# A change to a kernel

A Trainium2 kernel in Tile. Each change is traced through the code before it is run; then its result is given, and at the end why.

## The kernel

This version passes the check below. Parts that the changes do not touch are left out, as marked.

~~~python
from contextlib import ExitStack
import concourse.bass as bass
import concourse.tile as tile
from concourse import bass_isa, mybir
from concourse.masks import make_identity
from concourse._compat import with_exitstack
F32 = mybir.dt.float32
BF16 = mybir.dt.bfloat16
AF = mybir.ActivationFunctionType
ALU = mybir.AluOpType
AX = mybir.AxisListType
PSUM = bass.MemoryType.PSUM
DRAM = bass.MemoryType.DRAM
C = 128
HW = 28
T = HW * HW
HT = T // 2
MAGIC = 12582912.0
BN_EPS = 1e-5
VEC = dict(
    gamma1=1, beta1=1, gamma2=1, beta2=1,
    att_gamma=1, bq=1, bk=1,
    norm_w=1, norm_b=1, cwA=4, cbA=1, bdtA=1, DA=1, cwB=4, cbB=1, bdtB=1, DB=1, scale=1, Alog=30,
    cbT=2, DT=2, gn_gamma=1, gn_beta=1,
# ... lines 25 to 31 left out
def columns(widths):
    at, out = 0, {}
    for name, w in widths.items():
        out[name] = (at, at + w)
        at += w
    return out, at
VEC_AT, NVEC = columns(VEC)
PK3_AT, NPK3 = columns(PK3)
PK4_AT, NPK4 = columns(PK4)
TOK_AT = columns(PK4 | PK4_TOK)[0]
def halves(ap):
    return ap.rearrange("p (h x) -> p h x", h=2)
@with_exitstack
def tile_kernel(ctx: ExitStack, tc: tile.TileContext, x, w1t, w2t, m2t, vecs, pk3, pk4, out):
    nc = tc.nc
    NB = x.shape[0]
    cpool = ctx.enter_context(tc.tile_pool(name="cpool", bufs=1))
    dram = ctx.enter_context(tc.tile_pool(name="dram", bufs=1, space=DRAM))
    vec = cpool.tile([C, NVEC], F32, name="vec")
    nc.sync.dma_start(vec, vecs)
    def v(name, i=0, p=C):
        a = VEC_AT[name][0] + i
        return vec[:p, a : a + 1]
    ident = cpool.tile([C, C], F32, name="ident")
    make_identity(nc, ident)
    eps = cpool.tile([C, 1], F32, name="eps")
    nc.vector.memset(eps, BN_EPS)
    x2d = [dram.tile([C, T], F32, name=f"x2d{b}") for b in range(NB)]
    utd = [dram.tile([C, 2, T], F32, name=f"utd{b}") for b in range(NB)]
    ztd = [dram.tile([C, 2, T], F32, name=f"ztd{b}") for b in range(NB)]
    c2d, s2, b2x15 = conv_block(tc, cpool, dram, x, w1t, w2t, m2t, v, eps)
    tables = Tables(tc)
# ... lines 64 to 66 left out
def bn_affine(nc, pool, stats, gamma, beta, unit, eps, name):
    mv = pool.tile([C, 2], F32, name=f"mv{name}")
    nc.vector.bn_aggr(mv, stats.rearrange("p n s -> p (n s)"))
    std = pool.tile([C, 1], F32, name=f"std{name}")
    nc.scalar.activation(std, mv[:, 1:2], AF.Sqrt, bias=eps, scale=unit * unit)
    rstd = pool.tile([C, 1], F32, name=f"rstd{name}")
    nc.vector.reciprocal(rstd, std)
    s = pool.tile([C, 1], F32, name=f"s{name}")
    nc.vector.tensor_scalar(s, rstd, gamma, unit, ALU.mult, ALU.mult)
    ms = pool.tile([C, 1], F32, name=f"ms{name}")
    nc.vector.tensor_mul(ms, mv[:, 0:1], s)
    b15 = pool.tile([C, 1], F32, name=f"b15{name}")
# ... lines 79 to 83 left out
    taps = [(0, 0)] + [(dy, dx) for dy in (-1, 0, 1) for dx in (-1, 0, 1) if (dy, dx) != (0, 0)]
    for half in range(2):
        acc = ps[:, half, :HT].rearrange("p (h w) -> p h w", w=HW)
# ... lines 87 to 97 left out
def conv_block(tc, cpool, dram, x, w1t, w2t, m2t, v, eps):
    nc = tc.nc
    NB = x.shape[0]
    GRP = 2
    c1d = [dram.tile([C, GRP, T], F32, name=f"c1d{b}") for b in range(NB // GRP)]
    c2d = [dram.tile([C, T], F32, name=f"c2d{b}") for b in range(NB)]
    with ExitStack() as ctx:
        wp = ctx.enter_context(tc.tile_pool(name="wq", bufs=1))
        big = ctx.enter_context(tc.tile_pool(name="cv", bufs=3))
        ps = ctx.enter_context(tc.tile_pool(name="cvps", bufs=4, space=PSUM))
        def quantised(name, src, mask, dtype):
            w = wp.tile([C, 9 * C], F32, name="w", tag="wtmp", bufs=2)
            nc.sync.dma_start(w, src)
            if mask is not None:
                m = wp.tile([C, 9 * C], F32, name="m", tag="wtmp2")
                nc.sync.dma_start(m, mask)
                nc.vector.scalar_tensor_tensor(w, m, 0.5, w, ALU.is_gt, ALU.mult)
            t = wp.tile([C, 9 * C], F32, name="t", tag="wtmp3", bufs=2)
            nc.scalar.activation(t, w, AF.Tanh)
            mx = wp.tile([C, 1], F32, name=f"mx{name}")
            nc.vector.tensor_reduce(mx, t, AX.X, ALU.max, apply_absolute_value=True)
            mxa = wp.tile([C, 1], F32, name=f"mxa{name}")
            nc.gpsimd.partition_all_reduce(mxa, mx, C, bass_isa.ReduceOp.max)
            r = wp.tile([C, 1], F32, name=f"r{name}")
            nc.vector.tensor_scalar(r, mxa, 2.0, None, ALU.mult)
            nc.vector.reciprocal(r, r)
            nc.vector.tensor_scalar(t, t, r, 0.5, ALU.mult, ALU.add)
            nc.vector.tensor_scalar(t, t, 15.0, MAGIC, ALU.mult, ALU.add)
            nc.vector.tensor_scalar(t, t, MAGIC, 2.0, ALU.subtract, ALU.mult)
            q = wp.tile([C, 9, C], dtype, name=f"q{name}")
            nc.vector.tensor_scalar(q.rearrange("p k c -> p (k c)"), t, 15.0, None, ALU.subtract)
            return q
        q1 = quantised("1", w1t, None, F32)
        q2 = quantised("2", w2t, m2t, BF16)
        st1 = wp.tile([C, NB * 2, 6], F32, name="st1")
        for g in range(NB // GRP):
            xt = big.tile([C, GRP, T], F32, name="xt")
            nc.sync.dma_start(xt, x[g * GRP : (g + 1) * GRP].rearrange("b c t -> c b t"))
            raw = big.tile([C, GRP, T], F32, name="raw")
            for k in range(GRP):
                acc = ps.tile([C, 2, 512], F32, name="acc")
                conv3x3(nc, acc, q1, xt[:, k, :])
                nc.scalar.copy(halves(raw[:, k, :]), acc[:, :, :HT])
                for h in range(2):
                    nc.vector.bn_stats(st1[:, (g * GRP + k) * 2 + h, :], raw[:, k, h * HT : (h + 1) * HT])
            nc.sync.dma_start(c1d[g], raw)
        s1, b1x15 = bn_affine(nc, wp, st1, v("gamma1"), v("beta1"), 1.0 / 15.0, eps, "1")
        s1x15 = wp.tile([C, 1], F32, name="s1x15")
        nc.vector.tensor_scalar(s1x15, s1, 15.0, None, ALU.mult)
        st2 = wp.tile([C, NB * 2, 6], F32, name="st2")
        for g in range(NB // GRP):
            ld = big.tile([C, GRP, T], F32, name="xt")
            nc.sync.dma_start(ld, c1d[g])
            act = big.tile([C, GRP, T], F32, name="act")
            nc.scalar.activation(act, ld, AF.Relu, bias=b1x15, scale=s1x15)
            nc.vector.tensor_scalar(act, act, 15.0, MAGIC, ALU.min, ALU.add)
            qa = big.tile([C, GRP, T], BF16, name="qa")
            nc.vector.tensor_scalar(qa, act, MAGIC, None, ALU.subtract)
            for k in range(GRP):
                acc = ps.tile([C, 2, 512], F32, name="acc")
                conv3x3(nc, acc, q2, qa[:, k, :])
                raw = big.tile([C, T], F32, name="raw2")
                nc.scalar.copy(halves(raw), acc[:, :, :HT])
                for h in range(2):
                    nc.vector.bn_stats(st2[:, (g * GRP + k) * 2 + h, :], raw[:, h * HT : (h + 1) * HT])
                nc.sync.dma_start(c2d[g * GRP + k], raw)
        s2, b2x15 = bn_affine(nc, cpool, st2, v("gamma2"), v("beta2"), 1.0 / 225.0, eps, "2")
    return c2d, s2, b2x15
class Tables:
    def __init__(self, tc):
        self.tc, self.load, self.since = tc, None, []
    def behind(self, ins, others):
        for o in others:
            self.tc.add_manual_dep(
                ins.ins, o.ins.name,
                mybir.DependencyInfo(mybir.DependencyClass.NoSync, mybir.DependencyReason.DATA), reason="table",
            )
    def act(self, *args, **kw):
        ins = self.tc.nc.scalar.activation(*args, **kw)
        if args[2] in (AF.Exp, AF.Ln, AF.Silu):
            if self.load is not None:
                self.behind(ins, [self.load])
            self.since.append(ins)
    def use(self, name):
        ins = self.tc.nc.scalar.preload_act_table_set(name)
        self.behind(ins, self.since or ([] if self.load is None else [self.load]))
        self.load, self.since = ins, []
EXP_LN = "natural_log_exp_and_others"
SILU = "silu_and_others"
def attention_and_mamba(tc, tables, x, c2d, s2, b2x15, x2d, utd, ztd, pk3, pk4, vec, v, ident, eps):
    nc = tc.nc
    act = tables.act
    NB = x.shape[0]
    NT, TP = 7, 112
    NQ, NG = 5, 6
    QT, ET = T // 4, T // 8
    dram = tc.tile_pool(name="dram3", bufs=2, space=DRAM)
    with ExitStack() as ctx:
        dram = ctx.enter_context(dram)
        wp = ctx.enter_context(tc.tile_pool(name="w3", bufs=1))
        pk = wp.tile([C, NPK3], F32, name="pk")
        nc.sync.dma_start(pk, pk3[:, :NPK3])
        def w(name, a=0, b=None, p=C):
            lo, hi = PK3_AT[name]
            return pk[:p, lo + a : (hi if b is None else lo + b)]
        mean_w = wp.tile([C, C], F32, name="mean_w")
        nc.vector.memset(mean_w, 1.0 / C)
        wxc = wp.tile([C, 256], F32, name="wxc")
        wz = wp.tile([C, 256], F32, name="wz")
        nc.sync.dma_start(wz, pk4[:, TOK_AT["Wz"][0] : TOK_AT["Wz"][1]])
        taps = wp.tile([C, 4, 160], F32, name="taps")
        winz = wp.tile([C, 160], F32, name="winz")
        nc.vector.tensor_scalar(winz, w("WinT", 160), v("norm_w"), None, ALU.mult)
        bias = wp.tile([C, 2, 5], F32, name="bias")
        with tc.tile_pool(name="w3t", bufs=1) as tp, tc.tile_pool(name="w3p", bufs=1, space=PSUM) as pp:
            tmp2 = tp.tile([C, 256], F32, name="tmp2")
            nc.sync.dma_start(wxc, pk4[:, TOK_AT["P1"][0] : TOK_AT["P1"][1]])
            nc.sync.dma_start(tmp2, pk4[:, TOK_AT["P2"][0] : TOK_AT["P2"][1]])
            nc.vector.tensor_mul(wxc, wxc, tmp2)
            cwr = tp.tile([C, 4, 160], F32, name="cwr")
            nc.sync.dma_start(cwr.rearrange("p k d -> p (k d)"), pk3[:, NPK3:])
            winx = tp.tile([C, 160], F32, name="winx")
            nc.vector.tensor_scalar(winx, w("WinT", 0, 160), v("norm_w"), None, ALU.mult)
            nc.vector.tensor_tensor(taps, cwr, winx.unsqueeze(1).broadcast_to([C, 4, 160]), ALU.mult)
            inb_ps = pp.tile([C, 512], F32, name="inb_ps")
            inb = tp.tile([C, 4], F32, name="inb")
            for i, at in enumerate((0, 160)):
                nc.tensor.matmul(
                    inb_ps[:, i : i + 1], lhsT=w("WinT", at, at + C), rhs=v("norm_b"), start=True, stop=True
                )
                nc.vector.tensor_copy(inb[:, i : i + 1], inb_ps[:, i : i + 1])
            for i, at in enumerate((128, 288)):
                for j in range(4):
                    nc.tensor.matmul(
                        inb_ps[32 * j : 32 * j + 32, 2 + i : 3 + i], lhsT=w("WinT", at, at + 32), rhs=v("norm_b"),
                        start=True, stop=True,
                    )
                nc.vector.tensor_copy(inb[:, 2 + i : 3 + i], inb_ps[:, 2 + i : 3 + i])
            sums = tp.tile([C, 2, 4], F32, name="sums")
            for i, part in enumerate("AB"):
                nc.vector.tensor_copy(sums[:, i, 0:1], v(f"cw{part}", 0))
                for k in range(1, 4):
                    nc.vector.tensor_add(sums[:, i, k : k + 1], sums[:, i, k - 1 : k], v(f"cw{part}", k))
                nc.vector.tensor_scalar(sums[:, i], sums[:, i], inb[:, 2 * i : 2 * i + 1], None, ALU.mult)
                nc.vector.tensor_add(bias[:, i, 0:1], sums[:, i, 3:4], v(f"cb{part}"))
                nc.vector.tensor_copy(bias[:, i, 1:2], inb[:, 2 * i + 1 : 2 * i + 2])
                for t in range(3):
                    nc.vector.tensor_scalar(
                        bias[:, i, 2 + t : 3 + t], sums[:, i, 2 - t : 3 - t], -1.0, None, ALU.mult
                    )
        p2 = ctx.enter_context(tc.tile_pool(name="p3", bufs=2))
        p1 = ctx.enter_context(tc.tile_pool(name="p3b", bufs=1))
        st = ctx.enter_context(tc.tile_pool(name="st3", bufs=3))
        pss = ctx.enter_context(tc.tile_pool(name="pss3", bufs=2, space=PSUM))
        psh = ctx.enter_context(tc.tile_pool(name="psh3", bufs=1, space=PSUM))
        psy = ctx.enter_context(tc.tile_pool(name="psy3", bufs=1, space=PSUM))
        def side_psum(p=C):
            return pss.tile([C, 2, 512], F32, name="side")[:p]
        def product(dst, terms):
            for h in range(2):
                for i, (lhsT, rhs) in enumerate(terms):
                    nc.tensor.matmul(
                        dst[:, h, :HT], lhsT=lhsT, rhs=rhs[:, h * HT : (h + 1) * HT],
                        start=(i == 0), stop=(i == len(terms) - 1),
                    )
        def quarters(dst, terms):
            for i, (lhsT, rhs) in enumerate(terms):
                for j in range(4):
                    nc.tensor.matmul(
                        dst[32 * j : 32 * j + 32], lhsT=lhsT, rhs=rhs[:, j * QT : (j + 1) * QT],
                        start=(i == 0), stop=(i == len(terms) - 1),
                    )
        def product_q(dst, a, lhsT4, rhs4):
            for h in range(2):
                nc.tensor.matmul(
                    dst[:, h, :HT], lhsT=a[0], rhs=a[1][:, h * HT : (h + 1) * HT], start=True, stop=False
                )
                for k in range(2):
                    nc.tensor.matmul(
                        dst[:, h, k * QT : (k + 1) * QT], lhsT=lhsT4(2 * h + k), rhs=rhs4, start=False, stop=(k == 1)
                    )
        A = wp.tile([C, NG * NQ], F32, name="A")
        a0 = VEC_AT["Alog"][0]
        act(A, vec[:, a0 : a0 + NG * NQ], AF.Exp)
        nc.vector.tensor_scalar(A, A, -1.0, None, ALU.mult)
        fold = wp.tile([C, 32], F32, name="fold")
        for r in range(4):
            nc.vector.tensor_copy(fold[32 * r : 32 * r + 32, :], ident[32 * r : 32 * r + 32, 32 * r : 32 * r + 32])
        def tmp(name, n=T):
            return p2.tile([C, n], F32, name=name, tag="tmp", bufs=7)
        def small(name):
            return p2.tile([C, QT], F32, name=name, tag="small", bufs=6)
        def before(b):
            raw = tmp("raw")
            nc.sync.dma_start(raw, c2d[b])
            idn = tmp("idn")
            nc.sync.dma_start(idn, x[b])
            nc.vector.scalar_tensor_tensor(raw, raw, s2, idn, ALU.mult, ALU.add)
            act(raw, raw, AF.Relu, bias=b2x15, scale=15.0)
            nc.vector.tensor_scalar(raw, raw, 15.0, MAGIC, ALU.min, ALU.add)
            x0 = p1.tile([C, T], F32, name="x0")
            nc.vector.tensor_scalar(x0, raw, MAGIC, 1.0 / 15.0, ALU.subtract, ALU.mult)
            qk = []
            for name, bq in (("WqT", "bq"), ("WkT", "bk")):
                acc = side_psum(16)
                product(acc, [(w(name), x0)])
                t = p1.tile([16, T], F32, name=name)
                act(halves(t), acc[:, :, :HT], AF.Identity, bias=v(bq, p=16))
                qk.append(t)
                yield
            qt, kt = qk
            vt_ps = side_psum(TP)
            for j in range(NT):
                nc.tensor.matmul(
                    vt_ps[:, j // 4, (j % 4) * C : (j % 4 + 1) * C],
                    lhsT=x0[:, j * TP : (j + 1) * TP], rhs=w("WvT"), start=True, stop=True,
                )
            vt = p1.tile([TP, NT, C], F32, name="vt")
            for h, n in ((0, 4), (1, 3)):
                nc.vector.tensor_tensor(
                    vt[:, 4 * h : 4 * h + n, :],
                    vt_ps[:, h, : n * C].rearrange("p (j c) -> p j c", c=C),
                    w("bv", p=TP).unsqueeze(1).broadcast_to([TP, n, C]),
                    ALU.add,
                )
            yield
            x1 = p2.tile([C, T], F32, name="x1", bufs=3)
            for i in range(NT):
                sc = side_psum(TP)
                product(sc, [(qt[:, i * TP : (i + 1) * TP], kt)])
                nmax = p2.tile([TP, 1], F32, name="nmax")
                nc.vector.tensor_reduce(nmax, sc[:, :, :HT], AX.XY, ALU.max, negate=True)
                e = p2.tile([TP, T], F32, name="e")
                den = p2.tile([TP, 1], F32, name="den")
                act(halves(e), sc[:, :, :HT], AF.Exp, bias=nmax, accum_out=den)
                rden = p2.tile([TP, 1], F32, name="rden")
                nc.vector.reciprocal(rden, den)
                diag = p2.tile([TP, TP], F32, name="diag")
                nc.vector.tensor_scalar(diag, ident[:TP, :TP], rden, None, ALU.mult)
                yield
                tr = side_psum(TP)
                for j in range(NT):
                    nc.tensor.matmul(
                        tr[:, j // 4, (j % 4) * TP : (j % 4 + 1) * TP],
                        lhsT=e[:, j * TP : (j + 1) * TP], rhs=diag, start=True, stop=True,
                    )
                et = p2.tile([TP, NT, TP], F32, name="et")
                for h, n in ((0, 4), (1, 3)):
                    act(
                        et[:, 4 * h : 4 * h + n, :],
                        tr[:, h, : n * TP].rearrange("p (j c) -> p j c", c=TP), AF.Copy,
                    )
                yield
                av = side_psum()[:, 0, :TP]
                for j in range(NT):
                    nc.tensor.matmul(av, lhsT=vt[:, j, :], rhs=et[:, j, :], start=(j == 0), stop=(j == NT - 1))
                cols = slice(i * TP, (i + 1) * TP)
                nc.vector.scalar_tensor_tensor(x1[:, cols], av, v("att_gamma"), x0[:, cols], ALU.mult, ALU.add)
            yield
            s = tmp("s")
            swapped = x1.rearrange("p (h w) -> p w h", w=HW)
            s_wh = s.rearrange("p (w h) -> p w h", h=HW)
            act(s[0:32], x1[0:32], AF.Copy)
            act(s[32:64], x1[32:64, ::-1], AF.Copy)
            act(s_wh[64:96], swapped[64:96], AF.Copy)
            act(s_wh[96:128], swapped[96:128, ::-1, ::-1], AF.Copy)
            acc = side_psum()
            product(acc, [(mean_w, s)])
            nc.vector.tensor_sub(halves(s), halves(s), acc[:, :, :HT])
            yield
            sq = tmp("sq")
            act(sq, s, AF.Square)
            acc = side_psum()
            product(acc, [(mean_w, sq)])
            act(halves(sq), acc[:, :, :HT], AF.Ln, bias=eps)
            act(sq, sq, AF.Exp, scale=-0.5)
            xn = tmp("xn", T + 3)
            nc.gpsimd.memset(xn[:, 0:3], 0.0)
            nc.gpsimd.tensor_tensor(xn[:, 3:], s, sq, ALU.mult)
            yield
            shifted = [xn[:, k : k + T] for k in range(4)]
            uA_ps = side_psum()
            product(uA_ps, [(taps[:, k, :C], shifted[k]) for k in range(4)])
            nc.vector.tensor_add(uA_ps[:, 0, 0:3], uA_ps[:, 0, 0:3], bias[:, 0, 2:5])
            uB_ps = side_psum()
            quarters(uB_ps[:, 0, :QT], [(taps[:, k, C:], shifted[k]) for k in range(4)])
            quarters(uB_ps[:, 1, :QT], [(winz[:, C:], shifted[3])])
            nc.vector.tensor_add(uB_ps[:32, 0, 0:3], uB_ps[:32, 0, 0:3], bias[:32, 1, 2:5])
            yield
            tables.use(SILU)
            uA = p2.tile([C, T], F32, name="uA")
            act(halves(uA), uA_ps[:, :, :HT], AF.Silu, bias=bias[:, 0, 0:1])
            zA_ps = side_psum()
            product(zA_ps, [(winz[:, :C], shifted[3])])
            uB = p2.tile([C, QT], F32, name="uB")
            act(uB, uB_ps[:, 0, :QT], AF.Silu, bias=bias[:, 1, 0:1])
            zB = p2.tile([C, QT], F32, name="zB")
            act(zB, uB_ps[:, 1, :QT], AF.Silu, bias=bias[:, 1, 1:2])
            zA = p2.tile([C, T], F32, name="zA")
            act(halves(zA), zA_ps[:, :, :HT], AF.Silu, bias=bias[:, 0, 1:2])
            tables.use(EXP_LN)
            yield
            acc = side_psum(56)
            product_q(acc, (w("WxA"), uA), lambda j: w("WxB", j * 56, (j + 1) * 56), uB)
            dbc = p1.tile([56, T], F32, name="dbc")
            act(halves(dbc), acc[:, :, :HT], AF.Copy)
            bcd = dram.tile([48, T], F32, name="bcd")
            nc.sync.dma_start(bcd, dbc[8:56])
            dt = dbc[:8]
            yield
            dud = dram.tile([2, 160, T], F32, name="dud")
            for i, part in enumerate("AB"):
                acc = side_psum()
                new, u = (tmp, uA) if i == 0 else (small, uB)
                if i == 0:
                    product(acc, [(w("WdtT", 0, C, 8), dt)])
                    acc, shape = acc[:, :, :HT], halves
                else:
                    quarters(acc[:, 0, :QT], [(w("WdtT", C, 160, 8), dt)])
                    acc, shape = acc[:, 0, :QT], lambda m: m
                b_dt = v(f"bdt{part}")
                ab = new("ab")
                act(shape(ab), acc, AF.Abs, bias=b_dt)
                pos = new("pos")
                nc.vector.tensor_scalar(shape(pos), acc, b_dt, 0.0, ALU.add, ALU.max)
                act(ab, ab, AF.Exp, scale=-1.0)
                w1 = new("w1")
                nc.vector.tensor_scalar(w1, ab, 1.0, None, ALU.add)
                nc.vector.scalar_tensor_tensor(ab, w1, 1.0, ab, ALU.subtract, ALU.subtract)
                act(w1, w1, AF.Ln)
                nc.gpsimd.tensor_tensor(pos, pos, ab, ALU.subtract)
                nc.gpsimd.tensor_tensor(pos, w1, pos, ALU.add)
                nc.gpsimd.tensor_tensor(ab, pos, u, ALU.mult)
                for m, src in enumerate((pos, ab)):
                    if i == 0:
                        nc.sync.dma_start(dud[m, :C], src)
                    else:
                        for j in range(4):
                            nc.sync.dma_start(
                                dud[m, C:, j * QT : (j + 1) * QT], src[32 * j : 32 * j + 32, :]
                            )
                yield
            return x1, (uA, uB), (zA, zB), bcd, dud
        def spread(tile, src):
            for r in range(4):
                nc.sync.dma_start(tile[32 * r : 32 * r + 32], src(r))
        def rows_bc(bcd, g):
            out = []
            for k, name in enumerate("BC"):
                t = p2.tile([C, T], F32, name=f"{name}r", bufs=2)
                n = 24 * k + 4 * g
                spread(t, lambda r: bcd[n + r : n + r + 1, :].broadcast_to([32, T]))
                out.append(t)
            return out
        def rows_d(dud, q):
            out = []
            for k, name in enumerate(("dr", "ur")):
                t = p2.tile([C, T], F32, name=name, bufs=NQ + 1)
                spread(t, lambda r: dud[k, 32 * q : 32 * q + 32, :])
                out.append(t)
            return out
        def scan(given, run):
            _, us, _, bcd, dud = given
            y = psy.tile([C, 2, 512], F32, name="y")
            d_rows = []
            bc_rows = [rows_bc(bcd, 0)]
            for q in range(NQ):
                d_rows.append(rows_d(dud, q))
            for g in range(NG):
                if g + 1 < NG:
                    bc_rows.append(rows_bc(bcd, g + 1))
                Bg, Cg = bc_rows[g]
                hs = []
                for q in range(NQ):
                    delta, du = d_rows[q]
                    k = g * NQ + q
                    h = st.tile([C, T], F32, name="h", bufs=7)
                    nc.gpsimd.tensor_tensor(h, du, Bg, ALU.mult)
                    if q in (2, 4):
                        a = psh.tile([C, 1024], F32, name="ah")[:, :T]
                        state = a
                    else:
                        a = st.tile([C, T], F32, name="a")
                        state = h if q % 2 else psh.tile([C, 1024], F32, name="ah")[:, :T]
                    act(a, delta, AF.Exp, scale=A[:, k : k + 1])
                    nc.vector.tensor_tensor_scan(state, a, h, 0.0, ALU.mult, ALU.add)
                    run(2)
                    (nc.gpsimd if q % 2 else nc.vector).tensor_tensor(h, state, Cg, ALU.mult)
                    hs.append(h)
                first, last = g == 0, g == NG - 1
                for hf in range(2):
                    for q in range(4):
                        nc.tensor.matmul(
                            y[32 * q : 32 * q + 32, hf, :HT], lhsT=fold, rhs=hs[q][:, hf * HT : (hf + 1) * HT],
                            start=first, stop=False, skip_group_check=True,
                        )
                for hf in range(2):
                    for j in range(4):
                        at = j * QT + hf * ET
                        nc.tensor.matmul(
                            y[32 * j : 32 * j + 32, hf, HT : HT + ET], lhsT=fold, rhs=hs[4][:, at : at + ET],
                            start=False, stop=last, skip_group_check=True,
                        )
            yA = p1.tile([C, T], F32, name="yA")
            nc.vector.scalar_tensor_tensor(halves(yA), halves(us[0]), v("DA"), y[:, :, :HT], ALU.mult, ALU.add)
            yB = p1.tile([C, QT], F32, name="yB")
            nc.vector.scalar_tensor_tensor(
                halves(yB), halves(us[1]), v("DB"), y[:, :, HT : HT + ET], ALU.mult, ALU.add
            )
            return yA, yB
        def after(b, given, ys):
            x1, _, zs = given[:3]
            for yo, z in zip(ys, zs):
                nc.gpsimd.tensor_tensor(yo, yo, z, ALU.mult)
            acc = side_psum()
            product_q(acc, (w("WoutA"), ys[0]), lambda j: w("WoutB", j * C, (j + 1) * C), ys[1])
            r = p1.tile([C, T], F32, name="r")
            r_hw = r.rearrange("p (h w) -> p w h", w=HW)
            back = r[:, ::-1]
            back_hw = r_hw[:, ::-1, ::-1]
            act(halves(r[0:32]), acc[0:32, :, :HT], AF.Copy)
            for h in range(2):
                act(back[32:64, h * HT : (h + 1) * HT], acc[32:64, h, :HT], AF.Copy)
                half = acc[:, h, :HT].rearrange("p (w h) -> p w h", h=HW)
                act(r_hw[64:96, h * 14 : (h + 1) * 14], half[64:96], AF.Copy)
                nc.vector.tensor_copy(back_hw[96:128, h * 14 : (h + 1) * 14], half[96:128])
            yield
            acc = side_psum()
            product(acc, [(w("fwT"), r)])
            x2 = p1.tile([C, T], F32, name="x2")
            nc.vector.scalar_tensor_tensor(halves(x2), acc[:, :, :HT], v("scale"), halves(x1), ALU.mult, ALU.add)
            nc.sync.dma_start(x2d[b], x2)
            yield
            for k, (dst, weight, bt) in enumerate(((utd, wxc, "cbT"), (ztd, wz, None))):
                accs = []
                for dh in range(2):
                    acc = side_psum()
                    product(acc, [(weight[:, dh * C : (dh + 1) * C], x2)])
                    accs.append(acc)
                if k == 0:
                    tables.use(SILU)
                for dh in range(2):
                    tok = tmp("tok")
                    act(halves(tok), accs[dh][:, :, :HT], AF.Silu, **(dict(bias=v(bt, dh)) if bt else {}))
                    nc.sync.dma_start(dst[b][:, dh, :], tok)
            tables.use(EXP_LN)
            yield
        given = {}
        def begin(b):
            given[b] = yield from before(b)
        def beside(b, ys):
            if b > 0:
                yield from after(b - 1, given.pop(b - 1), ys)
            if b + 1 < NB:
                yield from begin(b + 1)
        for _ in begin(0):
            pass
        ys = None
        for b in range(NB):
            steps = beside(b, ys)
            def run(n):
                for _ in range(n):
                    next(steps, None)
            ys = scan(given[b], run)
            for _ in steps:
                pass
        for _ in after(NB - 1, given.pop(NB - 1), ys):
            pass
def token_mamba(tc, tables, x2d, utd, ztd, pk4, v, ident, eps, out, NB):
    nc = tc.nc
    NPIX = NB * T
    G = 14
    NGRP = NPIX // (G * C)
    PX = G * C
    NS, ND, NK, DB = 16, 16, 8, 4
    NBLK = ND // DB
    F = DB * NS * G
    DG = DB * G
    chunks = [(g, min(4, G - g)) for g in range(0, G, 4)]
    dram = tc.tile_pool(name="dram4", bufs=1, space=DRAM)
    with ExitStack() as ctx:
        dram = ctx.enter_context(dram)
        wp = ctx.enter_context(tc.tile_pool(name="w4", bufs=1))
        A = wp.tile([C, 512], F32, name="A")
        pk = wp.tile([C, NPK4], F32, name="pk")
        nc.sync.dma_start(pk, pk4[:, :NPK4])
        ap = ctx.enter_context(tc.tile_pool(name="a4", bufs=2))
        p2 = ctx.enter_context(tc.tile_pool(name="p4", bufs=2))
        p1 = ctx.enter_context(tc.tile_pool(name="p4b", bufs=1))
        db = ctx.enter_context(tc.tile_pool(name="db4", bufs=5))
        cp = ctx.enter_context(tc.tile_pool(name="c4", bufs=4))
        xrp = ctx.enter_context(tc.tile_pool(name="xr4", bufs=4))
        ps = ctx.enter_context(tc.tile_pool(name="ps4", bufs=3, space=PSUM))
        psd = ctx.enter_context(tc.tile_pool(name="psd4", bufs=1, space=PSUM))
        psh = ctx.enter_context(tc.tile_pool(name="psh4", bufs=1, space=PSUM))
        psy = ctx.enter_context(tc.tile_pool(name="psy4", bufs=2, space=PSUM))
        def w(name, a=0, b=None):
            lo, hi = PK4_AT[name]
            return pk[:, lo + a : (hi if b is None else lo + b)]
        grp = wp.tile([C, C], F32, name="grp")
        nc.vector.memset(grp, 0.0)
        for i in range(4):
            nc.vector.memset(grp[32 * i : 32 * i + 32, 32 * i : 32 * i + 32], 1.0 / 32.0)
        ygd = [dram.tile([C, PX], F32, name=f"ygd{i}") for i in range(2)]
        act = tables.act
        act(A, w("Alog"), AF.Exp)
        nc.vector.tensor_scalar(A, A, -1.0, None, ALU.mult)
        def bank():
            return ps.tile([C, 512], F32, name="bank")
        xr = {}
        def finish_image(b):
            xo = xr.pop(b)
            stats = p2.tile([C, 2, 6], F32, name="stats")
            for h in range(2):
                nc.vector.bn_stats(stats[:, h, :], xo[:, h * HT : (h + 1) * HT])
            mv = p2.tile([C, 2], F32, name="mv")
            nc.vector.bn_aggr(mv, stats.rearrange("p n s -> p (n s)"))
            acc = bank()
            nc.tensor.matmul(acc[:, 0:1], lhsT=grp, rhs=mv[:, 0:1], start=True, stop=True)
            sm = p2.tile([C, 8], F32, name="sm", bufs=4)
            nc.vector.tensor_copy(sm[:, 0:1], acc[:, 0:1])
            nc.vector.tensor_sub(sm[:, 1:2], mv[:, 0:1], sm[:, 0:1])
            nc.vector.scalar_tensor_tensor(sm[:, 2:3], sm[:, 1:2], sm[:, 1:2], mv[:, 1:2], ALU.mult, ALU.add)
            acc2 = bank()
            nc.tensor.matmul(acc2[:, 0:1], lhsT=grp, rhs=sm[:, 2:3], start=True, stop=True)
            act(sm[:, 3:4], acc2[:, 0:1], AF.Ln, bias=eps)
            act(sm[:, 4:5], sm[:, 3:4], AF.Exp, scale=-0.5)
            nc.vector.tensor_mul(sm[:, 5:6], sm[:, 4:5], v("gn_gamma"))
            nc.vector.tensor_mul(sm[:, 6:7], sm[:, 0:1], sm[:, 5:6])
            nc.vector.tensor_sub(sm[:, 7:8], v("gn_beta"), sm[:, 6:7])
            nc.vector.tensor_scalar(sm[:, 0:1], sm[:, 5:6], -1.0, None, ALU.mult)
            nc.vector.tensor_scalar(sm[:, 1:2], sm[:, 7:8], -1.0, None, ALU.mult)
            res = p1.tile([C, T], F32, name="res")
            nc.sync.dma_start(res, x2d[b])
            e = p1.tile([C, T], F32, name="gate")
            act(e, xo, AF.Exp, bias=sm[:, 1:2], scale=sm[:, 0:1])
            act(e, e, AF.Ln, bias=1.0)
            act(e, e, AF.Exp, scale=-1.0)
            nc.vector.tensor_scalar(xo, xo, sm[:, 5:6], sm[:, 7:8], ALU.mult, ALU.add)
# ... lines 637 to 640 left out
        def load_rows(src, k, dh, g, n):
            lo, hi = k * PX + g * C, k * PX + (g + n) * C
            t = cp.tile([C, 512], F32, name="rows", bufs=6)
            for b in range(lo // T, (hi - 1) // T + 1):
                p, q = max(lo, b * T), min(hi, (b + 1) * T)
                nc.sync.dma_start(t[:, p - lo : q - lo], src[b][:, dh, p - b * T : q - b * T])
            return t
        group = {}
        def x_proj(k):
            BC = p2.tile([C, NK, 2 * NS, G], F32, name="BC")
            BCf = BC.rearrange("p t j g -> p (t j) g")
            acc = psd.tile([C, 512], F32, name="dt")
# ... lines 653 to 674 left out
            small = p2.tile([C, 2, NK, G], F32, name="small")
            nc.vector.tensor_copy(small[:, 0].rearrange("p t g -> p (t g)"), acc[:, : NK * G])
            prod = p1.tile([C, NK, NS, G], F32, name="w1")
# ... lines 678 to 687 left out
        def of_tg(m):
            return m.unsqueeze(2).broadcast_to([C, NK, ND, G])
        def delta_u(k, dh):
            small = group[k][1]
            delta = p2.tile([C, NK, ND, G], F32, name="delta")
# ... lines 693 to 695 left out
            u = p2.tile([C, NK, ND, G], F32, name="u")
# ... lines 697 to 710 left out
            e = p1.tile([C, NK, ND, G], F32, name="e")
# ... lines 712 to 714 left out
            w1 = p1.tile([C, NK, ND, G], F32, name="w1")
# ... lines 716 to 724 left out
            diag = p1.tile([C, NK, ND, G], F32, name="diag")
            nc.vector.tensor_tensor(diag, u, of_tg(small[:, 1]), ALU.mult)
            half[k, dh] = delta, u, diag
        def exps(k, dh, i):
            delta = half[k, dh][0]
            a = ap.tile([C, NK - 1, DB, NS, G], F32, name="a")
            for d in range(DB):
                for n in range(NS):
                    col = (dh * ND + i * DB + d) * NS + n
                    act(a[:, :, d, n, :], delta[:, 1:, i * DB + d, :], AF.Exp, scale=A[:, col : col + 1])
            return a
        def block(k, dh, i, a, ysb):
            BC = group[k][0]
# ... lines 738 to 741 left out
            def B(t):
                return BC[:, t, :NS, :].rearrange("p n g -> p (n g)").unsqueeze(1).broadcast_to([C, DB, NS * G])
            def Cc(t):
                return BC[:, t, NS:, :].rearrange("p n g -> p (n g)").unsqueeze(1).broadcast_to([C, DB, NS * G])
            def of_dg(m):
                return m.unsqueeze(2).broadcast_to([C, DB, NS, G])
            def inject(t):
                x = db.tile([C, DB, NS, G], F32, name="db")
                nc.gpsimd.tensor_tensor(
                    x, of_dg(du[:, t, ds, :]), BC[:, t, :NS, :].unsqueeze(1).broadcast_to([C, DB, NS, G]), ALU.mult
                )
                return x
            at = lambda t: a[:, t - 1]
            h = psh.tile([C, 1024], F32, name="h")[:, :F]
            h_d = h.rearrange("p (d x) -> p d x", d=DB)
            late = p1.tile([C, 2, DB, NS, G], F32, name="late")
# ... lines 758 to 767 left out
            y = psy.tile([C, 512], F32, name="y")[:, : NK * DG]
# ... lines 769 to 775 left out
        def gate(k, dh, ysb):
            yf = ysb.rearrange("p t d g -> p (t d) g")
            for g, n in chunks:
# ... lines 779 to 786 left out
                yg = cp.tile([C, 512], F32, name="yg", bufs=3)
# ... lines 788 to 791 left out
                else:
                    yg0 = cp.tile([C, 512], F32, name="yg", bufs=3)
# ... lines 794 to 801 left out
                    while at < lo + m:
                        b, o = divmod(at, T)
                        c = min(lo + m - at, T - o)
                        if b not in xr:
                            xr[b] = xrp.tile([C, T], F32, name="xr")
# ... lines 807 to 809 left out
            if dh == 1:
                for b in sorted(xr):
                    if (b + 1) * T <= (k + 1) * PX:
                        yield from finish_image(b)
                        yield
        def take(steps, n):
            for _ in range(n):
                next(steps, None)
        halves_ = [(k, dh) for k in range(NGRP) for dh in range(2)]
        for _ in x_proj(0):
            pass
        for _ in delta_u(0, 0):
# ... lines 822 to 824 left out
        for q, (k, dh) in enumerate(halves_):
            following = halves_[q + 1] if q + 1 < len(halves_) else None
            ysb = p1.tile([C, NK, ND, G], F32, name="ysb")
# ... lines 828 to 845 left out
        for _ in ends:
            pass
def pack(np, widths, parts):
    cols = []
    for name, width in widths.items():
        a = np.asarray(parts[name])
        a = a.reshape(a.shape[0], -1)
        assert a.shape[1] == width, name
        if a.shape[0] < C:
            a = np.concatenate([a, np.zeros((C - a.shape[0], width), np.float32)], 0)
        cols.append(a)
    return np.ascontiguousarray(np.concatenate(cols, 1))
def host_layout(np, i):
# ... lines 859 to 862 left out
    tail = lambda a: np.tile(a[C:], (4,) + (1,) * (a.ndim - 1))
# ... lines 864 to 866 left out
    vecs = dict(
        gamma1=f("L0_conv_gamma1"), beta1=f("L0_conv_beta1"), gamma2=f("L0_conv_gamma2"), beta2=f("L0_conv_beta2"),
        att_gamma=np.tile(f("L1_conv_gamma"), C), bq=f("L1_conv_bq"), bk=f("L1_conv_bk"),
# ... lines 870 to 872 left out
        scale=np.tile(L2("scale"), C),
        Alog=alog.reshape(5, 32, 6, 4).transpose(3, 1, 2, 0).reshape(C, 30),
        cbT=np.tile(L3("conv_b").reshape(2, 16), 8).T, DT=np.tile(L3("D").reshape(2, 16), 8).T,
        gn_gamma=L3("gn_gamma"), gn_beta=L3("gn_beta"),
    )
    def by_quarter(a):
        out = np.zeros((4, 32, 4, a.shape[1]), np.float32)
        for j in range(4):
            out[j, :, j] = a
        return out.reshape(C, -1)
    W_x, W_out = L2("W_x").T, L2("W_out").T
    p3 = dict(
        WqT=f("L1_conv_Wq").T, WkT=f("L1_conv_Wk").T, WvT=f("L1_conv_Wv").T, bv=full(f("L1_conv_bv")),
        WinT=L2("W_in").T, WxA=W_x[:C], WxB=by_quarter(W_x[C:]), WdtT=L2("W_dt").T,
        WoutA=W_out[:C], WoutB=by_quarter(W_out[C:]), fwT=L2("fusion_w").T,
    )
# ... lines 889 to 897 left out
        for dh in range(2):
# ... lines 899 to 917 left out
def kernel(**inputs):
# ... lines 919 to 923 left out
    given, args = {}, []
    for name, a in arrays.items():
        given[f"in_{name}"] = a
        args.append(nc.dram_tensor(f"in_{name}", a.shape, mybir.dt.from_np(a.dtype), kind="ExternalInput").ap())
    NB = arrays["x"].shape[0]
    out = nc.dram_tensor("out", (NB, C, T), F32, kind="ExternalOutput").ap()
# ... lines 930 to 934 left out
~~~

## The check

Each version is built for the chip and then run in the instruction-level simulator with its race detector on. The run must end, and the outputs must be finite and agree with the reference within bounds. A version can fail by a data race, a semaphore race, a deadlock, NaN or inf, wrong values, a read of memory that it has not written, or a refusal by the build. The simulator fills memory that was never written with NaN and refuses most reads of bytes that still belong to an earlier tile. Tile gives a tile its slot at its first write; tiles of one tag take their slots in the order in which the code first writes them, while other ready work may be reordered; a deadlock over slots is found when the kernel is built.

## Change 1, to the kernel above

~~~diff
--- before.py
+++ after.py
@@ -182,6 +182,12 @@
         ins = self.tc.nc.scalar.preload_act_table_set(name)
         self.behind(ins, self.since or ([] if self.load is None else [self.load]))
         self.load, self.since = ins, []
+def yield_all(steps):
+    while True:
+        try:
+            next(steps)
+        except StopIteration as end:
+            return end.value
 EXP_LN = "natural_log_exp_and_others"
 SILU = "silu_and_others"
 def attention_and_mamba(tc, tables, x, c2d, s2, b2x15, x2d, utd, ztd, pk3, pk4, vec, v, ident, eps):
@@ -287,7 +293,7 @@
             return p2.tile([C, n], F32, name=name, tag="tmp", bufs=7)
         def small(name):
             return p2.tile([C, QT], F32, name=name, tag="small", bufs=6)
-        def before(b):
+        def attention(b):
             raw = tmp("raw")
             nc.sync.dma_start(raw, c2d[b])
             idn = tmp("idn")
@@ -321,12 +327,13 @@
                     ALU.add,
                 )
             yield
-            x1 = p2.tile([C, T], F32, name="x1", bufs=3)
+            x1 = p2.tile([C, T], F32, name="x1", bufs=4)
             for i in range(NT):
                 sc = side_psum(TP)
                 product(sc, [(qt[:, i * TP : (i + 1) * TP], kt)])
                 nmax = p2.tile([TP, 1], F32, name="nmax")
                 nc.vector.tensor_reduce(nmax, sc[:, :, :HT], AX.XY, ALU.max, negate=True)
+                yield
                 e = p2.tile([TP, T], F32, name="e")
                 den = p2.tile([TP, 1], F32, name="den")
                 act(halves(e), sc[:, :, :HT], AF.Exp, bias=nmax, accum_out=den)
@@ -353,7 +360,8 @@
                     nc.tensor.matmul(av, lhsT=vt[:, j, :], rhs=et[:, j, :], start=(j == 0), stop=(j == NT - 1))
                 cols = slice(i * TP, (i + 1) * TP)
                 nc.vector.scalar_tensor_tensor(x1[:, cols], av, v("att_gamma"), x0[:, cols], ALU.mult, ALU.add)
-            yield
+            return x1
+        def inputs(x1):
             s = tmp("s")
             swapped = x1.rearrange("p (h w) -> p w h", w=HW)
             s_wh = s.rearrange("p (w h) -> p w h", h=HW)
@@ -376,25 +384,26 @@
             nc.gpsimd.tensor_tensor(xn[:, 3:], s, sq, ALU.mult)
             yield
             shifted = [xn[:, k : k + T] for k in range(4)]
-            uA_ps = side_psum()
-            product(uA_ps, [(taps[:, k, :C], shifted[k]) for k in range(4)])
-            nc.vector.tensor_add(uA_ps[:, 0, 0:3], uA_ps[:, 0, 0:3], bias[:, 0, 2:5])
             uB_ps = side_psum()
             quarters(uB_ps[:, 0, :QT], [(taps[:, k, C:], shifted[k]) for k in range(4)])
             quarters(uB_ps[:, 1, :QT], [(winz[:, C:], shifted[3])])
             nc.vector.tensor_add(uB_ps[:32, 0, 0:3], uB_ps[:32, 0, 0:3], bias[:32, 1, 2:5])
+            zA_ps = side_psum()
+            product(zA_ps, [(winz[:, :C], shifted[3])])
+            zA = p2.tile([C, T], F32, name="zA")
+            act(halves(zA), zA_ps[:, :, :HT], AF.Identity, bias=bias[:, 0, 1:2])
+            uA_ps = side_psum()
+            product(uA_ps, [(taps[:, k, :C], shifted[k]) for k in range(4)])
+            nc.vector.tensor_add(uA_ps[:, 0, 0:3], uA_ps[:, 0, 0:3], bias[:, 0, 2:5])
             yield
             tables.use(SILU)
+            act(zA, zA, AF.Silu)
             uA = p2.tile([C, T], F32, name="uA")
             act(halves(uA), uA_ps[:, :, :HT], AF.Silu, bias=bias[:, 0, 0:1])
-            zA_ps = side_psum()
-            product(zA_ps, [(winz[:, :C], shifted[3])])
             uB = p2.tile([C, QT], F32, name="uB")
             act(uB, uB_ps[:, 0, :QT], AF.Silu, bias=bias[:, 1, 0:1])
             zB = p2.tile([C, QT], F32, name="zB")
             act(zB, uB_ps[:, 1, :QT], AF.Silu, bias=bias[:, 1, 1:2])
-            zA = p2.tile([C, T], F32, name="zA")
-            act(halves(zA), zA_ps[:, :, :HT], AF.Silu, bias=bias[:, 0, 1:2])
             tables.use(EXP_LN)
             yield
             acc = side_psum(56)
@@ -481,7 +490,7 @@
                         state = h if q % 2 else psh.tile([C, 1024], F32, name="ah")[:, :T]
                     act(a, delta, AF.Exp, scale=A[:, k : k + 1])
                     nc.vector.tensor_tensor_scan(state, a, h, 0.0, ALU.mult, ALU.add)
-                    run(2)
+                    run()
                     (nc.gpsimd if q % 2 else nc.vector).tensor_tensor(h, state, Cg, ALU.mult)
                     hs.append(h)
                 first, last = g == 0, g == NG - 1
@@ -528,39 +537,53 @@
             nc.vector.scalar_tensor_tensor(halves(x2), acc[:, :, :HT], v("scale"), halves(x1), ALU.mult, ALU.add)
             nc.sync.dma_start(x2d[b], x2)
             yield
-            for k, (dst, weight, bt) in enumerate(((utd, wxc, "cbT"), (ztd, wz, None))):
-                accs = []
+            toks = []
+            def token_rows(k, dst, weight):
                 for dh in range(2):
                     acc = side_psum()
                     product(acc, [(weight[:, dh * C : (dh + 1) * C], x2)])
-                    accs.append(acc)
-                if k == 0:
-                    tables.use(SILU)
-                for dh in range(2):
-                    tok = tmp("tok")
-                    act(halves(tok), accs[dh][:, :, :HT], AF.Silu, **(dict(bias=v(bt, dh)) if bt else {}))
-                    nc.sync.dma_start(dst[b][:, dh, :], tok)
+                    toks.append((acc, tmp("tok"), dst, dh))
+            token_rows(0, utd, wxc)
+            for acc, tok, dst, dh in toks:
+                act(halves(tok), acc[:, :, :HT], AF.Identity, bias=v("cbT", dh))
+            token_rows(1, ztd, wz)
+            yield
+            tables.use(SILU)
+            for i, (acc, tok, dst, dh) in enumerate(toks):
+                if i < 2:
+                    act(tok, tok, AF.Silu)
+                else:
+                    act(halves(tok), acc[:, :, :HT], AF.Silu)
+                nc.sync.dma_start(dst[b][:, dh, :], tok)
             tables.use(EXP_LN)
             yield
-        given = {}
-        def begin(b):
-            given[b] = yield from before(b)
-        def beside(b, ys):
+        x1s, given = {}, {}
+        def attend(b):
+            if b < NB:
+                x1s[b] = yield from attention(b)
+        def prepare(b, ys):
             if b > 0:
                 yield from after(b - 1, given.pop(b - 1), ys)
             if b + 1 < NB:
-                yield from begin(b + 1)
-        for _ in begin(0):
-            pass
+                given[b + 1] = yield from inputs(x1s.pop(b + 1))
+        for b in range(2):
+            for _ in attend(b):
+                pass
+        given[0] = yield_all(inputs(x1s.pop(0)))
         ys = None
         for b in range(NB):
-            steps = beside(b, ys)
-            def run(n):
-                for _ in range(n):
-                    next(steps, None)
+            one, two = prepare(b, ys), attend(b + 2)
+            count = 0
+            def run():
+                nonlocal count
+                if count % 2 == 0:
+                    next(one, None)
+                next(two, None)
+                count += 1
             ys = scan(given[b], run)
-            for _ in steps:
-                pass
+            for steps in (one, two):
+                for _ in steps:
+                    pass
         for _ in after(NB - 1, given.pop(NB - 1), ys):
             pass
 def token_mamba(tc, tables, x2d, utd, ztd, pk4, v, ident, eps, out, NB):
~~~

### Trace

1. Hunks in the diff's order.
- `yield_all` is new: it drains a generator and returns its value.
- `before` becomes `attention(b)`, and `x1` goes from `bufs=3` to `bufs=4`.
- A new `yield` stands after `nmax`, so tag "side" (pool `pss3`, 2 slots of 2 banks) keeps `sc` across it.
- `attention` returns `x1`. `inputs(x1)` starts at `s = tmp("s")`.
- In `inputs` the order becomes `uB_ps`, `zA_ps`, `zA` (Identity), `uA_ps`, `yield`. `tables.use(SILU)` follows, and `zA` gets an in-place Silu.
- `run(2)` becomes `run()`.
- `after` computes two `tok` by Identity, fills two more side tiles, yields, then loads SILU.
- The driver now runs two generators. `one = prepare(b, ys)` steps on even counts and `two = attend(b + 2)` steps on every count.

2. Values across the split. `x1s[b]` is stored from the return of `attention`, and `inputs(x1s.pop(b + 1))` takes it. For b=0, images 0 and 1 are attended before the loop, so `x1s.pop(1)` finds its key. In trip b, `two` is drained to its end, so `x1s[b + 2]` exists in trip b+1. `given[b + 1]` is set before `scan(given[b + 1])`. Every name is bound before its use.

3. Is `bufs=4` enough for `x1`? During trip b the live tiles are image b-1 (read by `after`), b, b+1 and b+2, which makes four. The `x1` of image b+3 is first written after `after(b-1)` has been drained. Closed by `bufs=4`. The growth is 784*4 = 3136 bytes per partition. The visible pools come roughly to 190 KiB or less against about 208 KiB usable, so there is room.

4. Are the new operands legal? Identity on ScalarE reads PSUM and writes SBUF fp32. `act(zA, zA, AF.Silu)` is an elementwise in-place access on SBUF. `bias=bias[:, 0, 1:2]` is the same [128,1] operand as before. By value, adding the bias by Identity and then applying Silu equals Silu with the bias. The same holds for `cbT` on the first two `tok`. Nothing wrong there.

5. Table order. `use` puts the load behind every Exp, Ln and Silu in `self.since`. `act` puts each of those three functions behind `self.load`. Identity is not in `(AF.Exp, AF.Ln, AF.Silu)`, so it is unordered against loads; it is one of the cheap functions that the Trainium skill, on ScalarE activation LUTs, gives as filler in every set (it names copy and identity). Important for later: a SILU load waits for every Exp issued before it in program order, including those of the other generator.

6. Step table of `two`. Next 1 is the Q product, 2 the K product, 3 `vt`. Next 4 is `sc` of i=0 and `nmax` (call it P1). Next 5 is the Exp and `diag` (P2). Next 6 is `tr` and `et` (P3). Next 7 is `av` of i=0 and `sc` of i=1 (P1 again). So for n >= 4, (n-4) mod 3 = 0, 1, 2 gives P1, P2, P3.

7. Interleaving. With `if count % 2 == 0: next(one, None)` then `next(two, None)`, step m of `one` runs at count 2m-2, before step 2m-1 of `two`. Between steps m and m+1 of `one`, steps 2m-1 and 2m of `two` are issued.

8. Trip b=0. `one` is only `inputs`: step 1 `s`, 2 `xn`, 3 the three side tiles, 4 SILU. Between 3 and 4 come steps 5 and 6 of `two`, P2 and P3. Question: can three side tiles be filled while `sc` of step 4 holds a slot? `uB_ps` takes the other slot and `zA_ps` needs that of `sc`. The Exp of step 5 needs only `sc`, `nmax` and the present EXP_LN load, so it can be moved ahead and frees `sc`. Then `zA_ps` is filled, its Identity frees it, and `uA_ps` follows. `tr` of step 6 waits for `uB_ps` or `uA_ps`, but no Exp in `since` hangs on that `tr`. The SILU load can go. Closed for b=0.

9. Trip b=1, first hold. `one` is now `after(0)` then `inputs(x1s.pop(2))`. Steps: 1 `r`, 2 `x2`, 3 `token_rows` twice, 4 SILU. Between 3 and 4 come steps 5 and 6 of `two`, P2 and P3. `toks` 2 and 3 hold both slots until their Silu; the Exp of step 5 reads a `sc` whose first write precedes them in tag order. `tr` of step 6 comes behind, with no Exp of `two` after it before the load. No cycle.

10. Trip b=1, second hold. Step 5 is `s`, 6 is `xn`, 7 fills `uB_ps`, `zA_ps` and `uA_ps`, and 8 is `tables.use(SILU)`. Between 7 and 8 come steps 13 and 14 of `two`. (13-4) mod 3 = 0, so 13 is P1: `av = side_psum()[:, 0, :TP]` and then `sc = side_psum(TP)`. Step 14 is P2: `act(halves(e), sc[:, :, :HT], AF.Exp, ...)`. The phase differs from trip 0.

11. Follow the slots. Tag order is `uB_ps`, `zA_ps`, `uA_ps`, `av`, `sc`. After the Identity on `zA_ps`, the two slots belong to `uB_ps` and `uA_ps`. Their last readers are `act(halves(uA), uA_ps...AF.Silu...)`, `act(uB, ...)` and `act(zB, ...)`, all behind the SILU load. `av` cannot be first written until one slot is freed, and `sc` comes after `av`. The Exp of step 14 needs `sc`. That Exp was appended to `since` at count 13, and step 8 of `one` runs at count 14, so `self.behind(ins, self.since ...)` ties the load to it.

12. The cycle: SILU load -> Exp of i=3 -> `sc` -> `av` -> a side slot -> Silu of `uA` or of `uB`/`zB` -> SILU load. Can reordering break it? The first writes in tag "side" keep code order, so `av` and `sc` cannot pass `uA_ps`. The edge of `behind` is explicit. No other reader frees `uB_ps` or `uA_ps` earlier.

13. Does trip b=1 have attention running? `attend(3)` needs NB > 3. NB is `x.shape[0]`; `NPIX // (G * C)` with T=784 and 1792 pixels per group comes out whole only for multiples of 16, so NB >= 16 for full coverage. Image 3 exists, and `b + 1 < NB` also holds.

14. Remaining places. `accs` of `dbc` and the `dud` loop are freed within their step. The scan's `ah`, `h` and `a` tags do not touch "side". The `tmp` tag (7 slots) holds at most two waiting `tok`. `conv_block`, `finish_image`, `gate` and other partly omitted parts are not altered.

15. Forecast: the values, operands and tables look sound, and races are ordered by Tile. The one fault is the slot cycle of step 12, fixed by the step counts and so met on every schedule in trip 1. Slot deadlocks are found when the kernel is built, so the version should stop there as a deadlock.

Verdict before the run: it deadlocks (chance of passing: 4 in 100).

### Result

The version deadlocked.

~~~text
DeadlockException: Deadlock detected!
Tile side_5655 (needed by I-5656, InstMatmult from kernel.py::360) is waiting for a slot of tag 'side' (without tag= or offset=, a tile's tag is its name) of pool 'pss3' (bufs=2); all of that tag's slots are held by side_5618, side_5645.
Tile h_5937 (needed by I-5938, InstTensorTensor from kernel.py::484) is waiting for a slot of tag 'h' (without tag= or offset=, a tile's tag is its name) of pool 'st3' (bufs=7); all of that tag's slots are held by h_5735, h_5756, h_5780, h_5797, h_5835, h_5874, h_5917.
Tile Cr_5869 (needed by I-5870, InstDMACopy from kernel.py::452) is waiting for a slot of tag 'Cr' (without tag= or offset=, a tile's tag is its name) of pool 'p3' (bufs=2); all of that tag's slots are held by Cr_5567, Cr_5730.
If the tiles on a line above must be live at the same time, raise bufs= for their tag or give some of them another tag.
  line 953, in kernel: with tile.TileContext(nc) as tc:
~~~

## Trying a fix

Step 12 found it: `side_5655` (line 360) is `av`, and `side_5618`, `side_5645` are `uB_ps` and `uA_ps`. The `h` and `Cr` lines follow from the blocked loads. The repair must shift only the later gap of `one` off a P1, P2 pair.

~~~diff
--- before.py
+++ after.py
@@ -565,4 +565,5 @@
             if b > 0:
                 yield from after(b - 1, given.pop(b - 1), ys)
+                yield
             if b + 1 < NB:
                 given[b + 1] = yield from inputs(x1s.pop(b + 1))
~~~

From trip 1 on, the three tiles move to step 8 of `one` and the SILU load to step 9. Steps 15 and 16 of `two`, P3 and P1, fall between: `tr`, `av`, `sc`, but no Exp. The Exp of step 14 precedes the hold. Trip 0 and the hold in `after` keep their phases, and no tile is added. The remaining risk is a later fault that the deadlock hid. Chance of passing: 86 in 100.

The patched version passed the check.

The run confirms that shifting the phase ends the deadlock and that none hid behind it; the patched version was not run on a chip. It cures the fault and keeps both generators, at the price of one empty step of `one`. "Must shift only the later gap" is too strong: dropping the `yield` before `tables.use(SILU)` in `inputs`, which was not tried, would also keep that Exp out. The cure still rests on step counts.

## Why change 1 failed

The rule that decides is given with the check: tiles of one tag are first written in code order. With it goes the edge in `behind`, which puts a load behind every Exp already in `self.since`, whichever generator issued it. In the passing kernel a single generator, `beside`, ran attention and the inputs in sequence, so nothing took a side tile between `uA_ps`/`uB_ps` and the load.

On a chip. The build stops while the instructions are being ordered, so no program exists and nothing reaches a chip.

The trace in hindsight. The forecast before the run was right, by the real cause: steps 10 to 12 decided it, and the patched version bears them out, since moving the step counts alone was enough.

Step 3's "roughly 190 KiB" rests in part on widths in left-out lines; the patched version, with `bufs=4`, was built, so the space suffices. Step 13's NB >= 16 is inferred from full pixel coverage, as no printed line sets it; the waiting `av` shows that attention did run beside `inputs`. The message does not name the trip; trip 1 is likely. The trace named no second fault, and none showed.

To carry over. When two generators are interleaved and share a tag, list the tiles issued between one generator's long-held tile and the table load that the last readers of that tile wait for. Check whether that load is tied behind an instruction of the other generator that needs a later tile of the same tag while the held tiles fill all its slots.
